# A change to a kernel

A Trainium2 kernel in raw Bass. Each change is traced through the code before it is run; then its result is given, and at the end why.

## The inputs

From the reference program:

~~~python
kernel_name = 'mk_prb_d1_jaxref_r8_bfec6f'
_drawn_inputs = setup_inputs
def setup_inputs(seed: int=0):
    np.random.seed(seed)
    _w = jnp.asarray
    def _L0_attn_setup():
        import jax, jax.numpy as jnp
        import numpy as np
        HEAD_NUM = 16
        NEG_BIG = 1000000.0
        key = jax.random.key(seed)
        ks = jax.random.split(key, 5)
        E = 128
        B, S = (1, 512)
        x = jax.random.normal(ks[0], (B, S, E), dtype=jnp.float32)
        W1 = jax.random.normal(ks[1], (E, 3 * E), dtype=jnp.float32) * (1.0 / np.sqrt(E))
        b1 = jax.random.normal(ks[2], (3 * E,), dtype=jnp.float32) * 0.02
        Wp = jax.random.normal(ks[3], (E, E), dtype=jnp.float32) * (1.0 / np.sqrt(E))
        bp = jax.random.normal(ks[4], (E,), dtype=jnp.float32) * 0.02
        return {'x': x, 'W1': W1, 'b1': b1, 'Wp': Wp, 'bp': bp}
    _L0_attn_in = _L0_attn_setup()
    def _L0_ffn_setup():
        import jax, jax.numpy as jnp
        import numpy as np
        TOP_K = 2
        def _ffn(x, gw, uw, dw):
            return jax.nn.silu(x @ gw.T) * (x @ uw.T) @ dw.T
        key = jax.random.key(seed)
        ks = jax.random.split(key, 8)
        w = lambda k, shape: jax.random.normal(k, shape, jnp.float32) * 0.02
        return dict(x=jax.random.normal(ks[0], (4, 256, 128), jnp.float32), gate_w=w(ks[1], (8, 128)), expert_gate=w(ks[2], (8, 352, 128)), expert_up=w(ks[3], (8, 352, 128)), expert_down=w(ks[4], (8, 128, 352)), shared_gate=w(ks[5], (352, 128)), shared_up=w(ks[6], (352, 128)), shared_down=w(ks[7], (128, 352)))
    _L0_ffn_in = _L0_ffn_setup()
    _d = {'L0_attn_x': _L0_attn_in['x'], 'L0_attn_W1': _L0_attn_in['W1'], 'L0_attn_b1': _L0_attn_in['b1'], 'L0_attn_Wp': _L0_attn_in['Wp'], 'L0_attn_bp': _L0_attn_in['bp'], 'L0_ffn_gate_w': _L0_ffn_in['gate_w'], 'L0_ffn_expert_gate': _L0_ffn_in['expert_gate'], 'L0_ffn_expert_up': _L0_ffn_in['expert_up'], 'L0_ffn_expert_down': _L0_ffn_in['expert_down'], 'L0_ffn_shared_gate': _L0_ffn_in['shared_gate'], 'L0_ffn_shared_up': _L0_ffn_in['shared_up'], 'L0_ffn_shared_down': _L0_ffn_in['shared_down']}
    _x0 = _d['L0_attn_x']
    _d['L0_attn_x'] = jax.random.normal(jax.random.fold_in(jax.random.key(seed), 1), (8, 512, 128), dtype=_x0.dtype)
    del _x0
    return _d
def setup_inputs(seed=0):
    import zlib
    import numpy as np
    out = dict(_drawn_inputs(seed))
    spreads = {}
    factors = {'L0_attn_b1': 17.328,
     'L0_attn_bp': 15.961,
     'L0_ffn_gate_w': 8.0,
     'L0_ffn_expert_gate': 8.0,
     'L0_ffn_expert_up': 8.0,
     'L0_ffn_expert_down': 8.0,
     'L0_ffn_shared_gate': 5.959,
     'L0_ffn_shared_up': 5.908,
     'L0_ffn_shared_down': 5.937}
    for name, (base, spread) in spreads.items():
        noise = np.random.default_rng([zlib.crc32(name.encode()), seed]).standard_normal(out[name].shape)
        drawn = base * np.exp(spread * noise) if base else spread * noise
        out[name] = jnp.asarray(drawn.astype(out[name].dtype))
    for name, factor in factors.items():
        out[name] = (out[name] * factor).astype(out[name].dtype)
    return out
~~~

## The kernel

This version passes the check below. Parts that the changes do not touch are left out, as marked.

~~~python
from contextlib import ExitStack
import concourse.bass as bass
from concourse import mybir
F32 = mybir.dt.float32
F32R = mybir.dt.float32r
BF16 = mybir.dt.bfloat16
I32 = mybir.dt.int32
U32 = mybir.dt.uint32
ALU = mybir.AluOpType
ACT = mybir.ActivationFunctionType
AX = mybir.AxisListType
P = 128
E = 128
B, S = 8, 512
T = B * S
H = 16
D = E // H
NB = S // P
NT = T // P
HG = 4
NG = H // HG
NX = 8
F = 352
FC = 3
FR = F - 2 * P
NTILE = 2 * T // P + NX
SLOTS = NTILE * P
NPAIR = NTILE // 2
PR = 2 * P
SCALE = float(D) ** -0.5
EPS = 1e-5
NEG = -1.0e30
NU = 11
ST_KB = [0, 0, 0, 0, 1, 1, 1, 1, 2, 2, 3]
ST_HEADS = [[0], [1], [2], [3], [0], [1], [2], [3], [0, 1], [2, 3], [0, 1, 2, 3]]
MX_QB = [0, 1, 1, 2, 2, 2, 2, 3, 3, 3, 3]
MX_HEADS = [[0, 1, 2, 3], [0, 1], [2, 3], [0], [1], [2], [3], [0], [1], [2], [3]]
UB = NG * NU
AHEAD = NU + 6
AV_UNITS = [4, 8, 10, 11]
PRIME_AO, PRIME_T, PRIME_F, PRIME_ATOUT = 2, 2, 1, 1
def attention_moe_kernel(nc, x, w_qkv, b_qkv, w_out, b_out, gate_w, e_gu, e_down, s_gu, s_down, out):
    x_tok = x.rearrange("b s e -> (b s) e")
    out_tok = out.rearrange("b s e -> (b s) e")
    q_rows = nc.dram_tensor("q_rows", [H, 3 * D, S], F32, kind="Internal").ap()
    k_rows = nc.dram_tensor("k_rows", [H, 3 * D, S], F32, kind="Internal").ap()
    sorted_x = nc.dram_tensor("sorted_x", [SLOTS, E], F32, kind="Internal").ap()
    sorted_y = nc.dram_tensor("sorted_y", [SLOTS, E], F32, kind="Internal").ap()
    att_T = nc.dram_tensor("att_T", [B, E, S], F32, kind="Internal").ap()
    with ExitStack() as ctx:
        def sb(name, shape, dt=F32, stack=ctx):
            return stack.enter_context(nc.sbuf_tensor(name, shape, dt))
        def ps(name, shape, stack=ctx):
            return stack.enter_context(nc.psum_tensor(name, shape, F32))
        def sem(name):
            return ctx.enter_context(nc.semaphore(name))
# ... lines 57 to 59 left out
        before = sb("before", [P, P], BF16)
# ... lines 61 to 84 left out
        attn = ExitStack()
        q_bd, k_st = [], []
        for i in range(2):
            q_bd.append(sb(f"q_bd{i}", [P, H, S], F32R, attn))
            k_st.append(sb(f"k_st{i}", [P, NG, S], F32R, attn))
        v32 = [sb(f"v32_{i}", [P, NB, H, 32], F32, attn) for i in range(2)]
        q_hi = sb("q_hi", [P, S], F32R, attn)
# ... lines 92 to 99 left out
        m_row = [sb(f"m_row{g}", [HG * NB, P], F32R, attn) for g in range(NG)]
        one_row = sb("one_row", [1, S], F32, attn)
        inv_sum = sb("inv_sum", [P, NB * HG], F32, attn)
        logit = sb("logit", [P, NT, NX], F32, attn)
# ... lines 104 to 106 left out
        hot_bf = sb("hot_bf", [P, NT + 1, NX], BF16, attn)
        rank = sb("rank", [P, NT + 1, NX], F32, attn)
        four = sb("four", [P, NT, NX // 2], F32, attn)
        two = sb("two", [P, NT, NX // 4], F32, attn)
# ... lines 111 to 114 left out
        rows_i = sb("rows_i", [P, NX], I32, attn)
        rows_f = sb("rows_f", [P, NX], F32, attn)
        end_row = sb("end_row", [P, NX], F32, attn)
        base_row = sb("base_row", [P, NX], F32, attn)
        past = sb("past", [1, NTILE, NX], F32, attn)
        tile_f = sb("tile_f", [1, NTILE], F32, attn)
        first = ExitStack()
        x_all = sb("x_all", [P, NT, E], F32, first)
        first.close()
        probs = sb("probs", [P, NU, S], F32, attn)
        attn.close()
        ffn = ExitStack()
        egu = sb("egu", [P, NX, 2, F], F32, ffn)
        edn = sb("edn", [P, NX, FC, E], F32, ffn)
        sb("rest_of_batch_buffers", [P, (H + NG) * S - NX * (2 * F + FC * E)], F32, ffn)
        xg = [sb(f"xg{i}", [P, 2, E], F32, ffn) for i in range(2)]
        xgT = [sb(f"xgT{i}", [P, 2, P], F32, ffn) for i in range(2)]
        sg = sb("sg", [P, 2, F], F32, ffn)
        hid = sb("hid", [P, 2, F], F32, ffn)
        hidT = [sb(f"hidT{i}", [P, FC, 2, P], F32, ffn) for i in range(2)]
        y_sb = [sb(f"y_sb{i}", [P, 2, E], F32, ffn) for i in range(2)]
        s_sig = sb("s_sig", [P, FC, S], F32, ffn)
        s_hid = [sb(f"s_hid{i}", [P, FC, S], F32, ffn) for i in range(2)]
        a_in = [sb(f"a_in{i}", [P, S], F32, ffn) for i in range(2)]
        x_in = [sb(f"x_in{i}", [P, NB, E], F32, ffn) for i in range(2)]
        resT = sb("resT", [P, S], F32, ffn)
        picked = [sb(f"picked{i}", [P, 2, NB, E], F32, ffn) for i in range(2)]
        o_sb = [sb(f"o_sb{i}", [P, NB, E], F32, ffn) for i in range(2)]
        ffn.close()
        bank = [ps(f"bank{i}", [P, S]) for i in range(8)]
        st_bank, mx_bank, av_bank = bank[0:2], bank[2:4], bank[4:6]
        row_bank, proj_bank = bank[6], bank[7]
        x_ld = [sem(f"x_ld{i}") for i in range(4)]
        w_early, w_late, egu_ld = sem("w_early"), sem("w_late"), sem("egu_ld")
        consts, cleared, ones_set = sem("consts"), sem("cleared"), sem("ones_set")
        fill_done = sem("fill_done")
        stats, std_done = sem("stats"), sem("std_done")
        vec_p, stat1, o_half = sem("vec_p"), sem("stat1"), sem("o_half")
        xn_done, xT_done, xnT_done = sem("xn_done"), sem("xT_done"), sem("xnT_done")
        lg_done, lg_kept = sem("lg_done"), sem("lg_kept")
        vec = sem("vec")
        z_ready, e_ready, hot_ready, count_done, counts_kept, base_ready, routed = (
            sem(n) for n in ("z_ready", "e_ready", "hot_ready", "count_done", "counts_kept", "base_ready", "routed"))
        scattered, columns_set, vec_r = sem("scattered"), sem("columns_set"), sem("vec_r")
        qk_proj, qk_hi, qk_split = sem("qk_proj"), sem("qk_hi"), sem("qk_split")
        q_wr, k_wr = sem("q_wr"), sem("k_wr")
        qk_ld = [sem(f"qk_ld{i}") for i in range(2)]
        v_proj, v_biased, v_tr, v_ready = sem("v_proj"), sem("v_biased"), sem("v_tr"), sem("v_ready")
        mx_done, red_done, m_tr, m_ready = sem("mx_done"), sem("red_done"), sem("m_tr"), sem("m_ready")
        m_ld = [sem(f"m_ld{g}") for g in range(NG)]
        st_done, exp_done, masked, av_done, av_out, t_done = (sem(n) for n in ("st_done", "exp_done", "masked", "av_done", "av_out", "t_done"))
        inv_done, a_done, f_done, aT_ready, aT_st = (sem(n) for n in ("inv_done", "a_done", "f_done", "aT_ready", "aT_st"))
        xg_ld = [sem(f"xg_ld{i}") for i in range(2)]
        y_st = [sem(f"y_st{i}") for i in range(2)]
        xg_tr, xgT_done, gu_done, sg_done, hid_done, hid_tr, hidT_done, y_done, y_out = (
            sem(n) for n in ("xg_tr", "xgT_done", "gu_done", "sg_done", "hid_done", "hid_tr", "hidT_done", "y_done", "y_out"))
        sgu_done, ssig_done, shid_done, res_done, res_out, o_tr, o_base, o_sum = (
            sem(n) for n in ("sgu_done", "ssig_done", "shid_done", "res_done", "res_out", "o_tr", "o_base", "o_sum"))
        s_ld = [sem(f"s_ld{i}") for i in range(2)]
        got = [sem(f"got{i}") for i in range(2)]
        o_st = [sem(f"o_st{i}") for i in range(2)]
        block = ctx.enter_context(nc.Block())
        def half(b, par, n):
            if isinstance(b, int):
                return (b + n) // 2
            return b[1] + (par + n) // 2
        def at(b, par):
            return b if isinstance(b, int) else 2 * b[1] + par
        def shift(t, par, d):
            if isinstance(t, int):
                return t + d, (t + d) % 2
            return ("r", t[1] + (par + d) // 2), (par + d) % 2
        def loads_of(t):
            return t.rearrange("(g j) r t -> j r g t", j=HG)
        @block.sync
        def _(sp):
            for i in range(4):
                n = T // 4
                sp.dma_start(x_all[:, i * NT // 4:(i + 1) * NT // 4, :],
                             x_tok[i * n:(i + 1) * n, :].rearrange("(n p) e -> p n e", p=P)).then_inc(x_ld[i], 16)
                if i == 0:
                    sp.dma_start(gate[:], gate_w).then_inc(w_early, 16)
                    sp.dma_start(wqkv[:], w_qkv).then_inc(w_early, 16)
                    sp.dma_start(bqkv[:], b_qkv).then_inc(w_early, 16)
            def constant_rows(par):
                for g in range(NG):
                    sp.dma_start(k_st[par][P - 1:P, g, :].bitcast(F32), one_row[:]).then_inc(w_late, 16)
            sp.wait_ge(ones_set, 1)
            sp.wait_ge(cleared, 1)
            constant_rows(0)
            def split_rows_out(b, par):
                n = at(b, par)
                for c, (hi, lo, rows, done) in enumerate(((q_hi, q_lo, q_rows, q_wr), (k_hi, k_lo, k_rows, k_wr))):
                    sp.wait_ge(qk_split, sp.snap(2 * n + c + 1))
                    order = (hi, hi, lo) if c == 0 else (hi, lo, hi)
                    for r in range(3):
                        sp.dma_start(rows[:, r * D:(r + 1) * D, :], order[r][:].bitcast(F32)).then_inc(done, 16)
            def split_rows_in(b, par):
                n = at(b, par)
                sp.wait_ge(q_wr, sp.snap(48 * (n + 1)))
                sp.wait_ge(k_wr, sp.snap(48 * (n + 1)))
                for j in range(HG):
                    strip = slice(32 * j, 32 * j + 3 * D)
                    sp.dma_start(q_bd[par][strip, j:H:HG, :].bitcast(F32), loads_of(q_rows)[j]).then_inc(qk_ld[par], 16)
                    sp.dma_start(k_st[par][strip, :, :].bitcast(F32), loads_of(k_rows)[j]).then_inc(qk_ld[par], 16)
            def max_row_in(b, par, g):
                n = at(b, par)
                sp.wait_ge(m_ready, sp.snap(NG * n + g + 1))
                sp.dma_start(q_bd[par][P - 1:P, HG * g:HG * (g + 1), :].bitcast(F32), m_row[g][:].bitcast(F32)).then_inc(m_ld[g], 16)
            split_rows_out(0, 0)
            sp.wait_ge(cleared, 2)
            split_rows_in(0, 0)
            half_rows = SLOTS // P // 2 * E
            sp.wait_ge(cleared, 3)
            for i in range(2):
                sp.dma_start(sorted_x.rearrange("(p k) e -> p (k e)", p=P)[:, i * half_rows:(i + 1) * half_rows],
                             q_bd[1][:, 0:half_rows // S, :].bitcast(F32).rearrange("p h s -> p (h s)")).then_inc(fill_done, 16)
            sp.wait_ge(qk_ld[0], 16 * 2 * HG)
            max_row_in(0, 0, 0)
            split_rows_out(1, 1)
            sp.wait_ge(fill_done, 32)
            split_rows_in(1, 1)
            for g in range(1, NG - 1):
                max_row_in(0, 0, g)
            constant_rows(1)
            sp.dma_start(wout[:], w_out).then_inc(w_late, 16)
            sp.dma_start(bout[:], b_out).then_inc(w_late, 16)
            sp.dma_start(sgu[:], s_gu).then_inc(w_late, 16)
            sp.dma_start(sdn[:, 0:2, :], s_down[0:2 * P, :].rearrange("(c f) e -> f c e", f=P)).then_inc(w_late, 16)
            sp.dma_start(sdn[0:FR, 2, :], s_down[2 * P:F, :]).then_inc(w_late, 16)
            def attention(b, par, more, more2):
                n = at(b, par)
                nxt, _ = shift(b, par, 1)
                nxt2, _ = shift(b, par, 2)
                max_row_in(b, par, NG - 1)
                if more:
                    max_row_in(nxt, 1 - par, 0)
                if more2:
                    sp.wait_ge(qk_ld[1 - par], sp.snap(16 * 2 * HG * (half(b, par, 1) + 1)))
                    split_rows_out(nxt2, par)
                if more:
                    max_row_in(nxt, 1 - par, 1)
                if more2:
                    sp.wait_ge(st_done, sp.snap(UB * (n + 1)))
                    split_rows_in(nxt2, par)
                if more:
                    max_row_in(nxt, 1 - par, 2)
                dst = sp.snap(n * E) if not isinstance(n, int) else n * E
                sp.wait_ge(aT_ready, sp.snap(n + 1 + PRIME_ATOUT))
                sp.dma_start(att_T.rearrange("b e s -> (b e) s")[bass.ds(dst, E), :], a_T[:]).then_inc(aT_st, 16)
            with sp.Fori(0, B // 2 - 1) as i:
                for par in range(2):
                    attention(("r", i), par, True, True)
            attention(B - 2, 0, True, False)
            sp.wait_ge(st_done, UB * (B - 1))
            sp.dma_start(egu[:], e_gu).then_inc(egu_ld, 16)
            for c in range(2):
                sp.dma_start(edn[:, :, c, :], e_down[:, c * P:(c + 1) * P, :].rearrange("x f e -> f x e")).then_inc(egu_ld, 16)
# ... lines 273 to 277 left out
            def pair_rows(t, n):
                start = sp.snap(n * PR) if not isinstance(n, int) else n * PR
                return t[bass.ds(start, PR), :].rearrange("(k p) e -> p k e", p=P)
            for t in range(2):
                sp.dma_start(xg[t][:], pair_rows(sorted_x, t)).then_inc(xg_ld[t], 16)
            def expert_pair(t, par, load, store):
                n = at(t, par)
                if load:
                    sp.wait_ge(xg_tr, sp.snap(n + 1))
                    sp.dma_start(xg[par][:], pair_rows(sorted_x, n + 2)).then_inc(xg_ld[par], 16)
                if store:
                    sp.wait_ge(y_out, sp.snap(n - 1))
                    sp.dma_start(pair_rows(sorted_y, n - 2), y_sb[par][:]).then_inc(y_st[par], 16)
# ... lines 291 to 297 left out
            def last_in(b, par):
                n = at(b, par)
                src = n * E if isinstance(n, int) else sp.snap(n * E)
                tok = n * S if isinstance(n, int) else sp.snap(n * S)
                sp.dma_start(a_in[par][:], att_T.rearrange("b e s -> (b e) s")[bass.ds(src, E), :]).then_inc(s_ld[par], 16)
                sp.dma_start(x_in[par][:], x_tok[bass.ds(tok, S), :].rearrange("(n p) e -> p n e", p=P)).then_inc(s_ld[par], 16)
            def last_out(b, par):
                n = at(b, par)
                tok = n * S if isinstance(n, int) else sp.snap(n * S)
                sp.wait_ge(o_sum, sp.snap(n + 1))
                sp.dma_start(out_tok[bass.ds(tok, S), :].rearrange("(n p) e -> p n e", p=P), o_sb[par][:]).then_inc(o_st[par], 16)
# ... lines 309 to 320 left out
        def _(pool):
# ... lines 322 to 327 left out
            for k in range(2):
                ins = pool.memset(k_st[k][:].bitcast(F32), 0.0)
            ins.then_inc(cleared, 1)
            pool.memset(q_bd[0][:].bitcast(F32), 0.0).then_inc(cleared, 1)
# ... lines 332 to 351 left out
            def link(ins):
                chain[0] += 1
                ins.then_inc(vec_r, 1)
                pool.wait_ge(vec_r, chain[0])
            def over_experts(out, t, op):
                link(pool.tensor_tensor(four[:], t[:, :, 0:4], t[:, :, 4:8], op))
                link(pool.tensor_tensor(two[:], four[:, :, 0:2], four[:, :, 2:4], op))
                link(pool.tensor_tensor(out, two[:, :, 0], two[:, :, 1], op))
            def mask_block(n, g, kb):
                pool.wait_ge(exp_done, n * UB + g * NU + AV_UNITS[kb])
                first = ([0] + AV_UNITS)[kb]
                heads = len(ST_HEADS[first])
                w = S - kb * P
                diag = probs[:, first:AV_UNITS[kb], 0:heads * w].rearrange("p u (h w) -> p u h w", h=heads)[:, :, :, 0:P]
                pool.affine_select(out=diag, in_=diag, compare_op=ALU.is_ge, fill=0.0, base=0,
                                   pattern=[[0, HG // heads], [0, heads], [1, P]], channel_multiplier=-1).then_inc(masked, 1)
            for kb in range(NB):
                mask_block(0, 0, kb)
            pool.wait_ge(base_ready, 1)
            link(pool.tensor_tensor(slot[:], rank[:, 0:NT, :], base_row[:, None, :].broadcast_to(each), ALU.add))
            for c in range(2):
                link(pool.tensor_tensor(hot[c][:], hot[c][:], slot[:], ALU.mult))
                over_experts(slot_f[:, c, :], hot[c], ALU.add)
            pool.tensor_copy(slot_idx[:], slot_f[:]).then_inc(routed, 1)
            def scatter(n):
                for c in range(2):
                    pool.indirect_dma_start(sorted_x, bass.IndirectOffsetOnAxis(ap=slot_idx[:, c, n:n + 1], axis=0),
                                            xn_rows[:, n, :], None).then_inc(scattered, 16)
# ... lines 380 to 402 left out
        def _(pe):
            def project(n, c, done):
                pe.matmul(proj_bank[:], wqkv[:, c, :], xnT[:, bass.ds(n * S, S)], start=True, stop=True).then_inc(done, 1)
            def v_transposes(n):
                pe.wait_ge(v_biased, n + 1)
                for k in range(NB):
                    ins = pe.transpose(proj_bank[:, k * P:(k + 1) * P], vT[:, k * P:(k + 1) * P], ident[:])
                ins.then_inc(v_tr, 1)
            def max_unit(n, par, u):
                g, k = divmod(u, NU)
                qb, heads = MX_QB[k], MX_HEADS[k]
                w = (qb + 1) * P
                dst = mx_bank[u % 2]
                if isinstance(n, int) and n == 0:
                    dst = first_mx_bank[u % 3]
                    if u >= 3:
                        pe.wait_ge(red_done, u - 2)
                else:
                    pe.wait_ge(red_done, n * UB + u - 1)
                for i, j in enumerate(heads):
                    pe.matmul(dst[:, i * w:(i + 1) * w], q_bd[par][0:P - 1, HG * g + j, qb * P:(qb + 1) * P],
                              k_st[par][0:P - 1, g, 0:w], start=(i == 0), stop=False, skip_group_check=True)
                nh = len(heads)
                diag = dst[:, 0:nh * w].rearrange("p (h w) -> p h w", h=nh)[:, :, qb * P:w]
                pe.matmul(diag, ident_bf[:], mask_qk[:, 0:nh, :], start=False, stop=True, skip_group_check=True).then_inc(mx_done, 1)
            def max_transposes(n, g):
                pe.wait_ge(red_done, n * UB + NU * (g + 1))
                pe.transpose(row_bank[0:HG * NB, 0:P], neg_max[:, g].rearrange("p h n -> p (h n)"), ident[:]).then_inc(m_tr, 1)
            def score_unit(n, par, g, u):
                kb, heads = ST_KB[u], ST_HEADS[u]
                w = S - kb * P
                dst = st_bank[(g * NU + u) % 2]
                nh = len(heads)
                if not (isinstance(n, int) and n * UB + g * NU + u < 2):
                    pe.wait_ge(exp_done, n * UB + g * NU + u - 1)
                h0 = HG * g + heads[0]
                pe.matmul(dst[:, 0:nh * w], k_st[par][:, g, kb * P:(kb + 1) * P], q_bd[par][:, h0:h0 + nh, kb * P:S],
                          start=True, stop=True).then_inc(st_done, 1)
            def value_bundle(n, par, g, kb):
                pe.wait_ge(masked, (n * NG + g) * NB + kb + 1)
                dst = av_bank[g % 2]
                if kb == 0:
                    pe.wait_ge(av_out, n * NG + g - 1 + PRIME_AO)
                for j in range(HG):
                    u, lo = [(j, 0), (4 + j, 0), (8 + j // 2, j % 2 * 2 * P), (10, j * P)][kb]
                    w = S - kb * P
                    ins = pe.matmul(dst[32 * j:32 * j + 32, kb * P:S], v32[par][:, kb, HG * g + j, :], probs[:, u, lo:lo + w],
                                    start=(kb == 0), stop=(kb == NB - 1), skip_group_check=True)
                ins.then_inc(av_done, 1)
            def to_tokens(n, g, more):
                pe.wait_ge(av_out, n * NG + g + 1 + PRIME_AO)
                if more or g == 0:
                    pe.wait_ge(m_ready, (n + 1) * NG + g)
                else:
                    pe.wait_ge(a_done, n * NG + g)
                for k in range(NB):
                    ins = pe.transpose(row_bank[:, k * P:(k + 1) * P], av_sb[g % 2][:, k * P:(k + 1) * P], ident[:])
                ins.then_inc(t_done, 1)
            def to_features(n):
                pe.wait_ge(a_done, (n + 1) * NG)
                for k in range(NB):
                    ins = pe.transpose(row_bank[:, k * P:(k + 1) * P], a_tok[:, k, :], ident[:])
                ins.then_inc(f_done, 1)
            def x_transposes(b):
                pe.wait_ge(xn_done, b + 1)
                if b >= 2:
                    pe.wait_ge(xnT_done, b - 1)
                for n in range(NB):
                    ins = pe.transpose(bank[b % 2][:, n * P:(n + 1) * P], xn_rows[:, b * NB + n, :], ident[:])
                ins.then_inc(xT_done, 1)
            def router(b):
                pe.wait_ge(xnT_done, b + 1)
                for n in range(b * NB, (b + 1) * NB):
                    ins = pe.matmul(lg_bank[:, n * NX:(n + 1) * NX], xnT[:, n * P:(n + 1) * P], gate[:],
                                    start=(n == 0), stop=True, skip_group_check=True)
                ins.then_inc(lg_done, 1)
            def first_project(n, c):
                if n or c:
                    pe.wait_ge(qk_split, 2 * n + c)
                pe.wait_ge(xnT_done, n + 1)
                project(n, c, v_proj if c == 2 else qk_proj)
            lg_bank = bank[5]
            first_mx_bank = [bank[2], bank[3], bank[5]]
            pe.wait_ge(consts, 1)
            pe.wait_ge(w_early, 48)
            x_transposes(0)
            first_project(0, 0)
            x_transposes(1)
            x_transposes(2)
            first_project(0, 1)
            x_transposes(3)
            for b in range(3):
                router(b)
            for b in range(4, 6):
                x_transposes(b)
                router(b - 1)
            x_transposes(6)
            x_transposes(7)
            for b in range(5, 8):
                router(b)
            def token_counts():
                pe.wait_ge(hot_ready, 1)
                pe.wait_ge(v_ready, 1)
                all_blocks = proj_bank[:, 0:(NT + 1) * NX].rearrange("p (n x) -> p n x", x=NX)
                pe.matmul(all_blocks, before[:], hot_bf[:], start=True, stop=False, skip_group_check=True)
                for m in range(NT):
                    ins = pe.matmul(all_blocks[:, m + 1:, :], ones_bf[:], hot_bf[:, m:m + 1, :].broadcast_to([P, NT - m, NX]),
                                    start=False, stop=(m == NT - 1), skip_group_check=True)
                ins.then_inc(count_done, 1)
            pe.wait_ge(consts, 3)
            pe.wait_ge(qk_ld[0], 16 * 2 * HG)
            pe.wait_ge(w_late, 16 * NG)
            pe.wait_ge(lg_kept, 1)
            for u in range(NU):
                max_unit(0, 0, u)
            first_project(1, 0)
            max_transposes(0, 0)
            for u in range(NU, AHEAD):
                max_unit(0, 0, u)
            first_project(1, 1)
            pe.wait_ge(m_ld[0], 16)
            for u in range(NU):
                score_unit(0, 0, 0, u)
                for v in range(AHEAD + 3 * u, min(AHEAD + 3 * u + 3, UB)):
                    max_unit(0, 0, v)
                if u == 3:
                    pe.wait_ge(m_ready, 1)
                    max_transposes(0, 1)
                if u == 3:
                    pe.wait_ge(qk_split, 4)
                    project(0, 2, v_proj)
                if u == 5:
                    v_transposes(0)
                if u == 7:
                    pe.wait_ge(m_ready, 2)
                    max_transposes(0, 2)
                if u == 8:
                    pe.wait_ge(v_ready, 1)
                    value_bundle(0, 0, 0, 0)
                    token_counts()
            pe.wait_ge(m_ready, 3)
            pe.wait_ge(counts_kept, 1)
            def attention(b, par, more, more2):
                n = at(b, par)
                for k in range(NG):
                    g = (k + 1) % NG
                    sn, spar = (n, par) if g else (n + 1, 1 - par)
                    for u in range(NU):
                        if g or more:
                            if u == 0:
                                pe.wait_ge(m_ld[g], 16 * (sn + 1))
                                if g == 0:
                                    pe.wait_ge(v_ready, sn + 1)
                            score_unit(sn, spar, g, u)
                        if more:
                            if k == 0 and u == 0:
                                pe.wait_ge(qk_ld[1 - par], 16 * 2 * HG * (half(b, par, 1) + 1))
                            max_unit(n + 1, 1 - par, k * NU + u)
                        if u == 0:
                            value_bundle(n, par, k, 1)
                        if u == 1:
                            value_bundle(n, par, k, 2)
                        if u == 2:
                            value_bundle(n, par, k, 3)
                        if u == 3 and k == 0:
                            pe.wait_ge(aT_ready, n + PRIME_ATOUT)
                            max_transposes(n, NG - 1)
                        if u == 3 and k and more:
                            pe.wait_ge(a_done, n * NG + k)
                            max_transposes(n + 1, k - 1)
                        if u == 5:
                            to_tokens(n, k, more)
                        if u == 6 and (g or more):
                            value_bundle(sn, spar, g, 0)
                        if u == 8 and k == NG - 1:
                            to_features(n)
                        s = k * NU + u
                        if more and s == 4:
                            pe.wait_ge(qk_split, 2 * (n + 2))
                            project(n + 1, 2, v_proj)
                        if more and s == 8:
                            v_transposes(n + 1)
                        if more2 and s == 13:
                            pe.wait_ge(v_ready, n + 2)
                            project(n + 2, 0, qk_proj)
                        if more2 and s == 18:
                            pe.wait_ge(qk_split, 2 * (n + 2) + 1)
                            project(n + 2, 1, qk_proj)
            with pe.Fori(0, B // 2 - 1) as i:
                for par in range(2):
                    attention(("r", i), par, True, True)
            attention(B - 2, 0, True, False)
            attention(B - 1, 1, False, False)
            g_bank, u_bank = bank[0:2], bank[2:4]
            xgT_bank, hidT_bank, y_bank = bank[4], bank[5:7], bank[7]
            pe.wait_ge(aT_ready, B + PRIME_ATOUT)
            pe.wait_ge(exp_done, B * UB)
            pe.wait_ge(columns_set, 2)
            pe.wait_ge(egu_ld, 16 * 4)
            pe.wait_ge(w_late, 16 * (2 * NG + 5))
            def load_columns(step):
                clamped = "DVE clamps the expert before it multiplies"
                _, cols = nc.values_load_multi_w_load_instructions(
                    columns[0:1, bass.ds(step, 1), :].rearrange("o s c -> o (s c)"), engines=[mybir.EngineType.PE], min_val=0,
                    max_val=(NX - 1) * 2 * F, skip_runtime_bounds_check_because=clamped)
                return [c if k < 2 else nc.s_assert_within(c, 0, (NX - 1) * FC * E, skip_runtime_bounds_check_because=clamped)
                        for k, c in enumerate(cols)]
            def x_step(t, par):
                n = at(t, par)
                pe.wait_ge(xg_ld[par], 16 * (half(t, par, 0) + 1))
                for k in range(2):
                    ins = pe.transpose(xgT_bank[:, k * P:(k + 1) * P], xg[par][:, k, :], ident[:])
                ins.then_inc(xg_tr, 1)
            def gate_up(t, par, cols):
                pe.wait_ge(xgT_done, at(t, par) + 1)
                w = egu[:].rearrange("p x a f -> p (x a f)")
                for k in range(2):
                    pe.matmul(g_bank[k][:, 0:F], xgT[par][:, k, :], w[:, bass.ds(cols[k], F)], start=True, stop=True)
                    pe.matmul(u_bank[k][:, 0:F], xgT[par][:, k, :], w[:, bass.ds(cols[k] + F, F)], start=True, stop=True).then_inc(gu_done, 1)
            def down(t, par, cols):
                n = at(t, par)
                pe.wait_ge(hidT_done, n + 1)
                if not (isinstance(n, int) and n == 0):
                    pe.wait_ge(y_out, n)
                w = edn[:].rearrange("p x c e -> p (x c e)")
                for k in range(2):
                    for c in range(FC):
                        m = min(P, F - c * P)
                        ins = pe.matmul(y_bank[:, k * E:(k + 1) * E], hidT[par][0:m, c, k, :], w[0:m, bass.ds(cols[2 + k] + c * E, E)],
                                        start=(c == 0), stop=(c == FC - 1))
                ins.then_inc(y_done, 1)
            def hid_transposes(t, par):
                pe.wait_ge(hid_done, 2 * at(t, par) + 2)
                for k in range(2):
                    for c in range(FC):
                        m = min(P, F - c * P)
                        col = (c % 2 * 2 + k) * P
                        ins = pe.transpose(hidT_bank[c // 2][0:m, col:col + P], hid[:, k, c * P:c * P + m], ident[:])
                ins.then_inc(hid_tr, 1)
# ... lines 642 to 663 left out
            def shared_up(t, par):
                n = at(t, par)
                for c in range(FC):
                    m = min(P, F - c * P)
                    if not (isinstance(n, int) and n == 0):
                        pe.wait_ge(shid_done, FC * (n - 1) + c + 1)
                    for a in range(2):
                        ins = pe.matmul(bank[2 * c + a][0:m, :], sgu[:, a, c * P:c * P + m], xnT[:, bass.ds(n * S, S)], start=True, stop=True)
                    ins.then_inc(sgu_done, 1)
# ... lines 673 to 683 left out
            def back_to_tokens(t, par):
                n = at(t, par)
                pe.wait_ge(res_out, n + 1)
                if not (isinstance(n, int) and n == 0):
                    pe.wait_ge(o_base, n)
                for k in range(NB):
                    ins = pe.transpose(tok_bank[:, k * P:(k + 1) * P], resT[:, k * P:(k + 1) * P], ident[:])
                ins.then_inc(o_tr, 1)
# ... lines 692 to 702 left out
        @block.scalar
        def _(act):
            def split_high(n, c):
                dst, wr = ((q_hi, q_wr), (k_hi, k_wr))[c]
                act.wait_ge(qk_proj, 2 * n + c + 1)
                if not (isinstance(n, int) and n == 0):
                    act.wait_ge(wr, 48 * n)
                act.activation(dst[:], proj_bank[:], ACT.Identity, bias=bqkv[:, c:c + 1]).then_inc(qk_hi, 1)
            def first_std(i):
                act.wait_ge(stats, i + 1)
                q = slice(i * NT // 4, (i + 1) * NT // 4)
                act.activation(std[:, q], var[:, q], ACT.Sqrt).then_inc(std_done, 1)
            def xT_out(b):
                act.wait_ge(xT_done, b + 1)
                act.activation(xnT[:, b * S:(b + 1) * S], bank[b % 2][:], ACT.Copy).then_inc(xnT_done, 1)
            act.wait_ge(w_early, 48)
            first_std(0)
            xT_out(0)
            first_std(1)
            split_high(0, 0)
            xT_out(1)
            first_std(2)
            xT_out(2)
            xT_out(3)
            split_high(0, 1)
            xT_out(4)
            first_std(3)
            for b in range(5, 8):
                xT_out(b)
            act.wait_ge(lg_done, B)
            act.activation(lg[:].rearrange("p n x -> p (n x)"), bank[5][:, 0:NT * NX], ACT.Copy).then_inc(lg_kept, 1)
            act.wait_ge(z_ready, 1)
            act.activation(prob[:], logit[:], ACT.Exp).then_inc(e_ready, 1)
            split_high(1, 0)
            split_high(1, 1)
            def exp_unit(n, g, u):
                w = (S - ST_KB[u] * P) * len(ST_HEADS[u])
                act.wait_ge(st_done, n * UB + g * NU + u + 1)
                if u in (0, 4, 8, 10) and not (isinstance(n, int) and n + g == 0):
                    k = (0, 4, 8, 10).index(u)
                    act.wait_ge(av_done, (n * NG + g - 1) * NB + k + 1)
                act.activation(probs[:, u, 0:w], st_bank[(g * NU + u) % 2][:, 0:w], ACT.Exp, scale=SCALE).then_inc(exp_done, 1)
            def values_out(n, g):
                act.wait_ge(av_done, (n * NG + g + 1) * NB)
                act.wait_ge(t_done, n * NG + g - 1 + PRIME_T)
                act.activation(av_sb[g % 2][:], av_bank[g % 2][:], ACT.Copy).then_inc(av_out, 1)
            def attention(b, par, more, more2):
                n = at(b, par)
                for k in range(NG):
                    g = (k + 1) % NG
                    for u in range(NU):
                        if g or more:
                            exp_unit(n if g else n + 1, g, u)
                        if u == 3:
                            values_out(n, k)
                        s = k * NU + u
                        if more2 and s == 13:
                            split_high(n + 2, 0)
                        if more2 and s == 18:
                            split_high(n + 2, 1)
            for u in range(NU):
                exp_unit(0, 0, u)
                if u == 9:
                    act.wait_ge(count_done, 1)
                    act.activation(rank[:].rearrange("p n x -> p (n x)"), proj_bank[:, 0:(NT + 1) * NX], ACT.Copy).then_inc(counts_kept, 1)
            with act.Fori(0, B // 2 - 1) as i:
                for par in range(2):
                    attention(("r", i), par, True, True)
            attention(B - 2, 0, True, False)
            attention(B - 1, 1, False, False)
            g_bank, xgT_bank, y_bank = bank[0:2], bank[4], bank[7]
            def x_out(t, par):
                n = at(t, par)
                act.wait_ge(xg_tr, n + 1)
                if not (isinstance(n, int) and n < 2):
                    act.wait_ge(gu_done, 2 * n - 2)
                act.activation(xgT[par][:].rearrange("p k m -> p (k m)"), xgT_bank[:, 0:PR], ACT.Copy).then_inc(xgT_done, 1)
            def sigmoid_part(t, par):
                n = at(t, par)
                for k in range(2):
                    act.wait_ge(gu_done, 2 * n + k + 1)
                    if not (isinstance(n, int) and n < 1):
                        act.wait_ge(hid_done, 2 * n + k - 1)
                    act.activation(sg[:, k, :], g_bank[k][:, 0:F], ACT.Silu).then_inc(sg_done, 1)
            def result(t, par):
                n = at(t, par)
                act.wait_ge(y_done, n + 1)
                if not (isinstance(n, int) and n < 2):
                    act.wait_ge(y_st[par], 16 * half(t, par, 0))
                act.activation(y_sb[par][:].rearrange("p k e -> p (k e)"), y_bank[:, 0:2 * E], ACT.Copy).then_inc(y_out, 1)
            def expert_step(t, par, has_t, has_next, has_1):
                if has_t:
                    sigmoid_part(t, par)
                if has_next:
                    x_out(*shift(t, par, 1))
                if has_1:
                    result(*shift(t, par, -1))
            act.wait_ge(f_done, B + PRIME_F)
# ... lines 801 to 809 left out
            def shared_sigmoid(t, par):
                n = at(t, par)
                for c in range(FC):
                    m = min(P, F - c * P)
                    act.wait_ge(sgu_done, FC * n + c + 1)
                    if not (isinstance(n, int) and n == 0):
                        act.wait_ge(shid_done, FC * (n - 1) + c + 1)
                    act.activation(s_sig[0:m, c, :], bank[2 * c][0:m, :], ACT.Silu).then_inc(ssig_done, 1)
            def result_out(t, par):
                n = at(t, par)
                act.wait_ge(res_done, n + 1)
                if not (isinstance(n, int) and n == 0):
                    act.wait_ge(o_tr, n)
                act.activation(resT[:], bank[6][:], ACT.Identity, bias=bout[:, 0:1]).then_inc(res_out, 1)
# ... lines 824 to 832 left out
        def _(dve):
            chain = [0]
            def link(ins):
                chain[0] += 1
                ins.then_inc(vec, 1)
                dve.wait_ge(vec, chain[0])
            dve.memset(one_row[:], 1.0).then_inc(ones_set, 1)
            link(dve.memset(columns[:], 0))
            for i, (s_, n_) in enumerate(((av_out, PRIME_AO), (t_done, PRIME_T), (f_done, PRIME_F), (aT_ready, PRIME_ATOUT), (aT_st, 16))):
                dve.memset(primed[:, i:i + 1], 0.0).then_inc(s_, n_)
            QT = NT // 4
            def block_stats(i):
                dve.wait_ge(x_ld[i], 16)
                for n in range(i * QT, (i + 1) * QT):
                    ins = dve.bn_stats(bn[:, n, :], x_all[:, n, :])
                ins.then_inc(stat1, 1)
            def variance(i):
                q = slice(i * QT, (i + 1) * QT)
                dve.wait_ge(stat1, i + 1)
                for n in range(i * QT, (i + 1) * QT):
                    ins = dve.bn_aggr(mv[:, n, :], bn[:, n, :])
                link(ins)
                dve.tensor_scalar(var[:, q], mv[:, q, 1], EPS, None, ALU.add).then_inc(stats, 1)
# ... lines 856 to 866 left out
            def split_low(n, c):
                hi, lo, wr = ((q_hi, q_lo, q_wr), (k_hi, k_lo, k_wr))[c]
                dve.wait_ge(qk_hi, 2 * n + c + 1)
                if not (isinstance(n, int) and n == 0):
                    dve.wait_ge(wr, 48 * n)
                dve.scalar_tensor_tensor(out=lo[:], in0=proj_bank[:], scalar=bqkv[:, c:c + 1], in1=hi[:].bitcast(F32),
                                         op0=ALU.add, op1=ALU.subtract).then_inc(qk_split, 1)
            def value_bias(n):
                dve.wait_ge(v_proj, n + 1)
                if not (isinstance(n, int) and n == 0):
                    dve.wait_ge(v_tr, n)
                dve.tensor_scalar(vT[:], proj_bank[:], bqkv[:, 2:3], None, ALU.add).then_inc(v_biased, 1)
            def value_rows(n, par):
                dve.wait_ge(v_tr, n + 1)
                if not (isinstance(n, int) and n < 2):
                    dve.wait_ge(av_done, (n - 1) * NG * NB)
                dve.tensor_copy(v32[par][:].rearrange("p n h c -> p (n h) c")[:, :, 0:D],
                                proj_bank[:].rearrange("p (n d) -> p n d", d=D)).then_inc(v_ready, 1)
            dve.wait_ge(w_early, 48)
            block_stats(0)
# ... lines 887 to 917 left out
            dve.tensor_tensor(hot_bf[:, 0:NT, :], hot[0][:], hot[1][:], ALU.add).then_inc(hot_ready, 1)
            link(dve.scalar_tensor_tensor(out=pick[:], in0=best[0][:], scalar=1e-20, in1=best[1][:], op0=ALU.add, op1=ALU.add))
            link(dve.reciprocal(pick[:], pick[:]))
            for c in range(2):
                link(dve.tensor_tensor(topw[:, c, :], best[c][:], pick[:], ALU.mult))
            def reduce_unit(n, u):
                g, k = divmod(u, NU)
                qb, heads = MX_QB[k], MX_HEADS[k]
                w, nh = (qb + 1) * P, len(heads)
                src = [bank[2], bank[3], bank[5]][u % 3] if isinstance(n, int) and n == 0 else mx_bank[u % 2]
                dve.wait_ge(mx_done, n * UB + u + 1)
                dve.tensor_reduce(neg_max[:, g, heads[0]:heads[0] + nh, qb],
                                  src[:, 0:nh * w].rearrange("p (h w) -> p h w", h=nh), AX.X, ALU.max,
                                  negate=True).then_inc(red_done, 1)
            def max_rows(n, g):
                dve.wait_ge(m_tr, n * NG + g + 1)
                if not (isinstance(n, int) and n == 0):
                    dve.wait_ge(m_ld[g], 16 * n)
                dve.tensor_copy(m_row[g][:], row_bank[0:HG * NB, 0:P]).then_inc(m_ready, 1)
            def normalise(n, g):
                dve.wait_ge(t_done, n * NG + g + 1 + PRIME_T)
                o = row_bank[:].rearrange("p (n c) -> p n c", c=32)
                dve.reciprocal(inv_sum[:], o[:, :, D]).then_inc(inv_done, 1)
                dve.wait_ge(inv_done, n * NG + g + 1)
                if g == 0:
                    dve.wait_ge(f_done, n + PRIME_F)
                dve.tensor_tensor(a_tok[:, :, g * HG * D:(g + 1) * HG * D].rearrange("p n (h d) -> p n h d", d=D),
                                  row_bank[:].rearrange("p (n h c) -> p n h c", h=HG, c=32)[:, :, :, 0:D],
                                  inv_sum[:].rearrange("p (n h) -> p n h", h=HG)[:, :, :, None].broadcast_to([P, NB, HG, D]),
                                  ALU.mult).then_inc(a_done, 1)
            for u in range(UB):
                reduce_unit(0, u)
                if u == NU - 1:
                    split_low(1, 0)
                    max_rows(0, 0)
                if u == AHEAD - 1:
                    split_low(1, 1)
                if u == AHEAD + 12:
                    max_rows(0, 1)
                    value_bias(0)
                if u == AHEAD + 18:
                    value_rows(0, 0)
            max_rows(0, 2)
            dve.wait_ge(counts_kept, 1)
            link(dve.tensor_scalar(rows_i[:], rank[:, NT, :], float(P - 1), None, ALU.add))
            link(dve.tensor_scalar(rows_i[:], rows_i[:], -P, None, ALU.bitwise_and))
            link(dve.tensor_copy(rows_f[:], rows_i[:]))
            link(dve.tensor_tensor_scan(end_row[:], ones_f[:], rows_f[:], 0.0, ALU.mult, ALU.add))
            dve.tensor_tensor(base_row[:], end_row[:], rows_f[:], ALU.subtract).then_inc(base_ready, 1)
            tiles = [1, NTILE, NX]
            link(dve.tensor_tensor(past[:], end_row[0:1, None, :].broadcast_to(tiles), tile_start[:, :, None].broadcast_to(tiles), ALU.is_le))
            link(dve.tensor_reduce(tile_f[:], past[:], AX.X, ALU.add))
            pairs = tile_f[:].rearrange("o (p k) -> o p k", k=2)
            dve.tensor_scalar(columns[:, 0:NPAIR, 0:2], pairs, float(NX - 1), float(2 * F), ALU.min, ALU.mult).then_inc(columns_set, 1)
            dve.tensor_scalar(columns[:, 2:NPAIR + 2, 2:4], pairs, float(NX - 1), float(FC * E), ALU.min, ALU.mult).then_inc(columns_set, 1)
            def attention(b, par, more, more2):
                n = at(b, par)
                for k in range(NG):
                    for u in range(NU):
                        s = k * NU + u
                        if more:
                            reduce_unit(n + 1, s)
                        if u == 3 and k == 0:
                            max_rows(n, NG - 1)
                        if u == 3 and k and more:
                            max_rows(n + 1, k - 1)
                        if u == 6:
                            normalise(n, k)
                        if more and s == 4:
                            value_bias(n + 1)
                        if more and s == 8:
                            value_rows(n + 1, 1 - par)
                        if more2 and s == 13:
                            split_low(n + 2, 0)
                        if more2 and s == 18:
                            split_low(n + 2, 1)
                        if u == 9 and k == NG - 1:
                            dve.wait_ge(f_done, n + 1 + PRIME_F)
                            dve.wait_ge(aT_st, 16 * (n + 1))
                            dve.tensor_copy(a_T[:], row_bank[:]).then_inc(aT_ready, 1)
# ... lines 998 to 1003 left out
            def hidden(t, par):
                n = at(t, par)
                if not (isinstance(n, int) and n < 1):
                    dve.wait_ge(hid_tr, n)
                for k in range(2):
                    dve.wait_ge(sg_done, 2 * n + k + 1)
                    dve.tensor_tensor(hid[:, k, :], sg[:, k, :], u_bank[k][:, 0:F], ALU.mult).then_inc(hid_done, 1)
            def hiddenT_out(t, par):
                n = at(t, par)
                dve.wait_ge(hid_tr, n + 1)
                if not (isinstance(n, int) and n < 2):
                    dve.wait_ge(y_done, n - 1)
                dve.tensor_copy(hidT[par][:, 0:2].rearrange("p c k m -> p (c k m)"), hidT_bank[0][:])
                dve.tensor_copy(hidT[par][0:FR, 2].rearrange("p k m -> p (k m)"), hidT_bank[1][0:FR, 0:PR]).then_inc(hidT_done, 1)
# ... lines 1018 to 1025 left out
            def shared_hidden(t, par):
                n = at(t, par)
                for c in range(FC):
                    m = min(P, F - c * P)
                    dve.wait_ge(ssig_done, FC * n + c + 1)
                    if c == 0 and not (isinstance(n, int) and n < 2):
                        dve.wait_ge(res_done, n - 1)
                    dve.tensor_tensor(s_hid[par][0:m, c, :], s_sig[0:m, c, :], bank[2 * c + 1][0:m, :], ALU.mult).then_inc(shid_done, 1)
# ... lines 1034 to 1061 left out
_OUTS = [((B, S, E), "float32")]
def kernel(L0_attn_x, L0_attn_W1, L0_attn_b1, L0_attn_Wp, L0_attn_bp, L0_ffn_gate_w, L0_ffn_expert_gate,
# ... lines 1064 to 1079 left out
    for name, a in laid_out.items():
        a = np.ascontiguousarray(a)
        arrays[f"in_{name}"] = a
        args[name] = nc.dram_tensor(f"in_{name}", a.shape, mybir.dt.from_np(a.dtype), kind="ExternalInput").ap()
    (shape, dtype), = _OUTS
    out = nc.dram_tensor("out_0", shape, mybir.dt.from_np(np.dtype(dtype)), kind="ExternalOutput").ap()
# ... lines 1086 to 1089 left out
~~~

## The check

Each version is built for the chip and then run in the instruction-level simulator with its race detector on. The run must end, and the outputs must be finite and agree with the reference within bounds. A version can fail by a data race, a semaphore race, a deadlock, NaN or inf, wrong values, a read of memory that it has not written, or a refusal by the build. The simulator fills memory that was never written with NaN and refuses most reads of bytes that still belong to an earlier tile.

## Change 1, to the kernel above

~~~diff
--- before.py
+++ after.py
@@ -234,9 +234,9 @@
             split_rows_out(1, 1)
             sp.wait_ge(fill_done, 32)
             split_rows_in(1, 1)
+            constant_rows(1)
             for g in range(1, NG - 1):
                 max_row_in(0, 0, g)
-            constant_rows(1)
             sp.dma_start(wout[:], w_out).then_inc(w_late, 16)
             sp.dma_start(bout[:], b_out).then_inc(w_late, 16)
             sp.dma_start(sgu[:], s_gu).then_inc(w_late, 16)
@@ -502,7 +502,7 @@
                 router(b)
             def token_counts():
                 pe.wait_ge(hot_ready, 1)
-                pe.wait_ge(v_ready, 1)
+                pe.wait_ge(qk_split, 2)
                 all_blocks = proj_bank[:, 0:(NT + 1) * NX].rearrange("p (n x) -> p n x", x=NX)
                 pe.matmul(all_blocks, before[:], hot_bf[:], start=True, stop=False, skip_group_check=True)
                 for m in range(NT):
@@ -515,8 +515,10 @@
             pe.wait_ge(lg_kept, 1)
             for u in range(NU):
                 max_unit(0, 0, u)
+            max_transposes(0, 0)
+            token_counts()
+            pe.wait_ge(counts_kept, 1)
             first_project(1, 0)
-            max_transposes(0, 0)
             for u in range(NU, AHEAD):
                 max_unit(0, 0, u)
             first_project(1, 1)
@@ -539,9 +541,8 @@
                 if u == 8:
                     pe.wait_ge(v_ready, 1)
                     value_bundle(0, 0, 0, 0)
-                    token_counts()
             pe.wait_ge(m_ready, 3)
-            pe.wait_ge(counts_kept, 1)
+            pe.wait_ge(w_late, 16 * 2 * NG)
             def attention(b, par, more, more2):
                 n = at(b, par)
                 for k in range(NG):
@@ -733,6 +734,8 @@
             act.activation(lg[:].rearrange("p n x -> p (n x)"), bank[5][:, 0:NT * NX], ACT.Copy).then_inc(lg_kept, 1)
             act.wait_ge(z_ready, 1)
             act.activation(prob[:], logit[:], ACT.Exp).then_inc(e_ready, 1)
+            act.wait_ge(count_done, 1)
+            act.activation(rank[:].rearrange("p n x -> p (n x)"), proj_bank[:, 0:(NT + 1) * NX], ACT.Copy).then_inc(counts_kept, 1)
             split_high(1, 0)
             split_high(1, 1)
             def exp_unit(n, g, u):
@@ -762,9 +765,6 @@
                             split_high(n + 2, 1)
             for u in range(NU):
                 exp_unit(0, 0, u)
-                if u == 9:
-                    act.wait_ge(count_done, 1)
-                    act.activation(rank[:].rearrange("p n x -> p (n x)"), proj_bank[:, 0:(NT + 1) * NX], ACT.Copy).then_inc(counts_kept, 1)
             with act.Fori(0, B // 2 - 1) as i:
                 for par in range(2):
                     attention(("r", i), par, True, True)
@@ -948,8 +948,9 @@
             for u in range(UB):
                 reduce_unit(0, u)
                 if u == NU - 1:
+                    max_rows(0, 0)
+                if u == NU + 2:
                     split_low(1, 0)
-                    max_rows(0, 0)
                 if u == AHEAD - 1:
                     split_low(1, 1)
                 if u == AHEAD + 12:
~~~

### Trace

1. The hunks in order:
- SP: `constant_rows(1)` (four DMAs to `k_st[1]` row 127, `w_late`) moves ahead of `max_row_in(0, 0, 1)` and `max_row_in(0, 0, 2)`.
- PE: `token_counts` waits `qk_split` 2 instead of `v_ready` 1.
- PE: `max_transposes(0, 0)`, `token_counts()` and `counts_kept` now precede `first_project(1, 0)`.
- PE: the late call and its `counts_kept` wait go; `pe.wait_ge(w_late, 16 * 2 * NG)` comes in.
- ACT: the `rank` copy moves ahead of `split_high(1, 0)`; its old place in the exp loop goes.
- DVE: `split_low(1, 0)` moves from u = 10 to u = 13, after `max_rows(0, 0)`.

2. Who holds `proj_bank` at the early count? Block 0's k projection is read by ACT `split_high(0, 1)`, then by DVE `split_low(0, 1)`, which waits `qk_hi` 2 and raises `qk_split` to 2. The new wait covers both reads. V of block 0 is not projected until u == 3 of the score loop, so `v_ready` protected only the old position. 33 * 8 = 264 fp32 columns fit the 512-column bank.

3. Can the next projection overwrite the counts? PE waits `counts_kept` 1, raised by the ACT copy into `rank`, before `first_project(1, 0)`. That closes it. The DVE reader of `rank` still waits `counts_kept`; `before`, `ones_bf` and `hot_bf` are read after `consts` 3 and `hot_ready`. The filling of the last `hot_bf` row is not printed.

4. Does the early count form a cycle? DVE raises `hot_ready` before its reduce loop. ACT has issued `e_ready` before waiting `count_done`. PE has issued max units 0 to 10, and its transpose waits `red_done` 11, which DVE reaches at u = 10. DVE then waits `m_tr` 1 in `max_rows(0, 0)`, and PE supplies it before the count. The count needs nothing later from ACT, and ACT needs only the count. No cycle.

5. Delayed split, with numbers: reduce 13 needs `mx_done` 14, so PE must pass `first_project(1, 0)`, whose `qk_split` 2 is met. Unit 13 waits `red_done` 11 (12 - 1 = u - 2) and unit 16 waits 14. DVE has completed reduce 13 before `split_low(1, 0)`, and its `qk_hi` 3 comes from ACT after `qk_proj` 3. `first_project(1, 1)` then waits `qk_split` 3; at u = 16 DVE performs `split_low(1, 1)`. Units, splits and projections all advance.

6. Later users of `proj_bank`: `project(0, 2, v_proj)` waits `qk_split` 4; `v_transposes(0)` waits `v_biased`; `v_ready` 1 is still waited at u == 8 before the attention loop projects again. `row_bank` is released through `m_ready` 1 before `max_transposes(0, 1)`.

7. Could the moved constants satisfy the first `pe.wait_ge(w_late, 16 * NG)` of 64? Before `constant_rows(1)`, SP performs `max_row_in(0, 0, 0)`, which waits `m_ready` 1. That depends on PE's transpose, behind the wait for 64. Only the first four DMAs can fill that wait. The constants also follow the `cleared` 1 wait, and max units read rows 0 to 126 only, so row 127 meets no early reader.

8. What can satisfy the new wait for 128? The first four DMAs give 64 and the four of `constant_rows(1)` give 64 more. After them SP waits `m_ready` 2 and 3 in the two `max_row_in` calls, then issues `wout`, `bout`, `sgu` and two `sdn` loads, all on `w_late`. PE waits `m_ready` 3, then `w_late` 128. SP needs only that same `m_ready` 3 to issue `wout`; nothing makes it wait for PE to pass 128, nor for the constants to complete. Total is 13 * 16 = 208.

9. Does issue on one SP queue order the increments? The Trainium skill's page "DMA: Bandwidth & Descriptors" says completion is not FIFO per issuing engine, and that increments of a later DMA in flight can fill a count while an earlier one has not landed. Say three constants finished (112) and `wout` adds 16: 128 is reached with one row absent. The matmul of `score_unit(1, 1, 0, u)` reads all of `k_st[1]`, row 127 included, later on. The final wait for 208 needs every increment and is unambiguous; this one is not.

10. Ranking: the certain structural fault is the wait for 128, which different increments can meet. Whether a stale row 127 would follow is not traced here. The early count is ordered throughout. The forecast is a semaphore race on `w_late`; the remaining doubt is whether the detector treats DMAs of one queue as completing in order.

Verdict before the run: it fails with a semaphore race (chance of passing: 27 in 100).

### Result

The version failed with a semaphore race.

~~~text
SemaphoreRace: SP (I-117) increments semaphore 105:w_late from 128 to 144 and is not ordered after PE (I-1602)'s wait for it >= 128, which can be met by SP (I-109) (incremented it to 80), SP (I-110) (incremented it to 96), SP (I-111) (incremented it to 112), SP (I-112) (incremented it to 128) and also by SP (I-110) (incremented it to 96), SP (I-111) (incremented it to 112), SP (I-112) (incremented it to 128) and this update: on hardware the wait may pass after either.
~~~

## Trying a fix

Step 9 found it: I-117, likely the `wout` load, takes `w_late` from 128 to 144 and can fill PE's wait (I-1602) for one of I-109 to I-112, the constants. SP must see 128 itself before `wout`; the wait for 64 is safe by step 7.

~~~diff
--- before.py
+++ after.py
@@ -238,4 +238,5 @@
             for g in range(1, NG - 1):
                 max_row_in(0, 0, g)
+            sp.wait_ge(w_late, 16 * 2 * NG)
             sp.dma_start(wout[:], w_out).then_inc(w_late, 16)
             sp.dma_start(bout[:], b_out).then_inc(w_late, 16)
~~~

With SP held at 128, only the eight constant DMAs can supply the count, so `wout` and the four later loads are ordered after every increment that PE counts. SP has already issued all eight, so the new wait needs nothing from PE and closes no cycle. The final count stays 208. What remains is a second fault behind this one, in the moved count or in a left-out user of `w_late`; the trace found the count ordered. Chance of passing: 90 in 100.

The patched version passed the check.

The run confirms that the wait before `wout` removes the race and that SP can pass it without deadlock; the patched version was not run on a chip. The patch cures the fault. It gives up the overlap of the five weight loads with the landing of the constants. "SP must see 128" is too strong: a semaphore of their own for those five loads would also do, with the wait for 208 split to match. "likely the `wout` load" is an inference.

## Why change 1 failed

A wait for a partial count is safe from an increment that is ordered after the wait, or after the increments that the wait counted; the later loads had neither order. The Trainium skill's DMA page gives the reason: completion is not FIFO per issuing engine. Before the change, PE waited only for 64, with later increments held behind `max_transposes(0, 0)`, and for the full total. The run reports only the ambiguous wait. It does not show that a stale row 127 would reach a score: the version before the change read that row of `k_st[1]` with no PE wait on `w_late` between 64 and the full total, and it passed.

The trace in hindsight. The forecast was right, and steps 8 and 9 decided it. The total recounts as 8 + 5 = 13 DMAs, 208. Step 9 overstates one read: `score_unit(1, 1, 0, u)` reads all 128 rows of `k_st[1]` but only group 0, so a constant missing in another group would meet only that group's scores. Step 7 holds: `m_ready` 1 needs PE's transpose, which follows the wait for 64. The result settles step 10's doubt: the semaphore check does not take DMAs of one queue as completing in order. Step 3 left the filling of the last `hot_bf` row open as unprinted; the patched version keeps the early count and passes.

To carry over. When a wait is added for a partial count of a semaphore that several DMAs share, check whether a later DMA on that semaphore can be issued before the wait has passed and before the counted DMAs have completed; the order of issue on one queue does not order the increments.
